# A change to a kernel

A Trainium2 kernel in raw Bass. Each change is traced through the code before it is run; then its result is given, and at the end why.

## The inputs

From the reference program:

~~~python
kernel_name = 'mk_lm_tower_d1_tok_ids1024_r4_4e2a29'
~~~

The reference program's inputs, by name, type and shape:

~~~text
x: int32 [4, 512]
L0_tok_weight: float32 [256, 50257]
L0_tok_bias: float32 [256]
L0_attn_x_r: float32 [1, 1, 256]
L0_attn_x_w: float32 [1, 1, 256]
L0_attn_x_k: float32 [1, 1, 256]
L0_attn_x_v: float32 [1, 1, 256]
L0_attn_x_a: float32 [1, 1, 256]
L0_attn_x_g: float32 [1, 1, 256]
L0_attn_w0: float32 [1, 1, 256]
L0_attn_w1: float32 [256, 64]
L0_attn_w2: float32 [64, 256]
L0_attn_a0: float32 [1, 1, 256]
L0_attn_a1: float32 [256, 64]
L0_attn_a2: float32 [64, 256]
L0_attn_v0: float32 [1, 1, 256]
L0_attn_v1: float32 [256, 32]
L0_attn_v2: float32 [32, 256]
L0_attn_g1: float32 [256, 128]
L0_attn_g2: float32 [128, 256]
L0_attn_k_k: float32 [1, 1, 256]
L0_attn_k_a: float32 [1, 1, 256]
L0_attn_r_k: float32 [4, 64]
L0_attn_Wr: float32 [256, 256]
L0_attn_Wk: float32 [256, 256]
L0_attn_Wv: float32 [256, 256]
L0_attn_Wo: float32 [256, 256]
L0_attn_ln_w: float32 [256]
L0_attn_ln_b: float32 [256]
L0_ffn_w_red: float32 [256, 16]
L0_ffn_wg: float32 [8, 16]
L0_ffn_W1: float32 [8, 256, 512]
L0_ffn_b1: float32 [8, 512]
L0_ffn_W2: float32 [8, 512, 256]
L0_ffn_b2: float32 [8, 256]
~~~

## The kernel

This version passes the check below. Parts that the changes do not touch are left out, as marked.

~~~python
import functools
from contextlib import ExitStack
import concourse.bass as bass
from concourse import mybir
F32 = mybir.dt.float32
U32 = mybir.dt.uint32
ALU = mybir.AluOpType
ACT = mybir.ActivationFunctionType
AX = mybir.AxisListType
B, T, C = 4, 512, 256
H, HS = 4, 64
L = 32
TILES = T // L
CH = 2
SLABS = TILES // CH
BLK = CH * B
NT = BLK * L
# ... lines 18 to 20 left out
E, HID, G = 8, 512, 16
HC = HID // 128
# ... lines 23 to 29 stand in the diff
LN_EPS, GN_EPS, KEY_LEAST = 1e-5, 0.00064, 1e-24
ORDER = """E.norm:3 E.turn:3 E.fold:3 E.mean:3
Q.X0:0 F.xn:2 P.norm:1 O.red:-1 Q.T0:0 P.v:1 Q.X1:0 P.lv:1 Q.T1:0 P.lwa:1 F.xT:2 O.yn:-1 N.st:-2
# ... lines 33 to 46 stand in the diff
    steps = [(step[:step.index(":")], int(step[step.index(":") + 1:])) for step in ORDER]
    least, most = min(ahead for _, ahead in steps), max(ahead for _, ahead in steps)
    for turn in range(-most, SLABS - 1):
        for step, ahead in steps:
            if 0 <= turn + ahead < SLABS:
                yield step, turn + ahead
    for step in LAST:
        yield step[:step.index(":")], int(step[step.index(":") + 1:])
def build(nc, table, tokens, tok_bias, consts, W, w1, w2, a1, a2, v1, v2, g1, g2, w_red, wg, W1, W2, b2, kept, out):
    ctx = ExitStack()
    with ctx:
        def sem(name):
            return ctx.enter_context(nc.semaphore(name))
        at = [0]
        WORDS = 52000
        arena = ctx.enter_context(nc.sbuf_tensor("arena", [128, WORDS], F32))
        def carve(*dims):
            n = 1
            for d in dims:
                n *= d
            flat = arena[:, at[0]:at[0] + n]
            at[0] += n
            assert at[0] <= WORDS, at[0]
            if len(dims) == 1:
                return flat
            names = "abcdef"[:len(dims)]
            return flat.rearrange(f"p ({' '.join(names)}) -> p {' '.join(names)}",
                                  **{k: d for k, d in zip(names[:-1], dims[:-1])})
        res = xn2 = carve(TILES, C)
        cst = {}
# ... lines 77 to 83 left out
        ln_w, ln_b = cst["ln_rows"][:, 0:C], cst["ln_rows"][:, C:2 * C]
# ... lines 85 to 88 left out
        stdev2, rstd2, less_mean2 = carve(TILES), carve(TILES), carve(TILES)
        eps_ln, eps_gn, lift = carve(1), carve(1), carve(1)
# ... lines 91 to 100 stand in the diff
        xT = carve(2, CH + 1, B * L)
        xx = carve(2, NT).rearrange("p a (b t) -> p a b t", b=BLK)
        mix = [carve(2, NT) for _ in range(3)]
# ... lines 104 to 117 left out
        ysq, yn, z = carve(CH, C), carve(CH, C), carve(CH, C)
        yvar, yrs = carve(UN), carve(UN)
        zT = carve(2, NT)
        attn_end = at[0]
        woT = carve(2, 2, 128)
        from_x, std1, low_x = carve(TILES, E), carve(TILES), carve(NT)
        W2_sb = carve(E * HC * C)
        b2_sb = carve(E * C)
# ... lines 126 to 144 stand in the diff
        x_sT = [carve(2, 128) for _ in range(2)]
        h_pre = [carve(HC, 128) for _ in range(2)]
        hT = [carve(HC, 128) for _ in range(2)]
        o_b, o_s = ([carve(C) for _ in range(2)] for _ in range(2))
        ps = ctx.enter_context(nc.psum_tensor("ps", [128, 8, 512], F32))
        names = """wg_sum wg_inv fold_ps fold_ok route_ps top_ok route consts_in bias_in wk_in wr_in weights_in ids_in rows_in0 rows_in1 rows_in zeroed m_half w_half s_half biased res_ok stats1_ok
        mom1_ok sd1_ok rstd1_ok lessm_ok xn_ok xT_ps xT_carry xT_ok xx_ok mix_ok k_ps kk_ok sq_ok r_ps v_ps v_ok lv_ps lv_ok
        vd_ok lwa_ps la_ok vga_ps a_ok t1_ok vg_ok vs_ok v2_ok wup_ps sig_ok lg_ps g_ps g_ok cum_ps invp_ok nrm_ps nmax_ok
        lnk_ok key_ok rk_ok ar_ok rt_ps rt_ok kP_ok bP_ok tokk_ps tokk_ok tokb_ps tokb_ok vsum_ok vmean_ok vc_ok rtv_ok
# ... lines 154 to 160 stand in the diff
        block = ctx.enter_context(nc.Block())
        def after(engine, name, n, most=None):
            if n > 0:
                engine.wait_ge(s[name], n if most is None else min(n, most))
        def quarter(b):
            return slice(L * b, L * b + L)
        def half(e):
# ... lines 168 to 174 left out
        def flat(x):
            return x.rearrange("p a b -> p (a b)")
# ... lines 177 to 179 left out
        def _(sp):
# ... lines 181 to 186 left out
            sp.dma_start(w_sb["v"], W[2]).then_inc(s["weights_in"], 16)
            for dst, src in ((v1_sb, v1), (w1_sb, w1), (a1_sb, a1), (g1_sb, g1)):
                sp.dma_start(dst, src[:, :, :]).then_inc(s["weights_in"], 16)
            for dst, src, rows in ((w2_sb, w2, 65), (a2_sb, a2, 128), (v2_sb, v2, 33), (g2_sb, g2, 128)):
                sp.dma_start(dst[0:rows, :], src[:, :]).then_inc(s["weights_in"], 16)
            sp.dma_start(wo_sb[:, :, 0:C], W[3]).then_inc(s["weights_in"], 16)
            sp.wait_ge(s["zero_ok"], 1)
            sp.dma_start(kept[0:1, :].rearrange("r (w x) -> r w x", w=2), zero_row[0:1, :].unsqueeze(1).broadcast_to([1, 2, C])).then_inc(s["trash_in"], 16)
            def keep(i):
                of = kept[1 + i * CH * 128:1 + (i + 1) * CH * 128, :].rearrange("(c p) (w x) -> p c w x", p=128, w=2)
# ... lines 197 to 203 stand in the diff
            sp.dma_start(b2_sb, b2[:, :]).then_inc(s["b2_in"], 16)
            for i in range(SLABS):
                keep(i)
            def load_w(q):
                if q >= WB:
                    sp.wait_ge(s["pre_ok"], q - WB + 1)
                e = sp.value_load(owner[0:1, q:q + 1], min_val=0, max_val=E - 1)
                sp.dma_start(W1_s[q % WB], W1[bass.ds(e, 1)].rearrange("e p x -> (e p) x")).then_inc(s[f"w1_in{q % WB}"], 16)
            sp.wait_ge(s["owner_u"], 1)
# ... lines 213 to 217 left out
        def _(pool):
# ... lines 219 to 227 left out
            def emit(step, i):
                n, par = i + 1, i % 2
                if step == "F.stats":
                    pool.wait_ge(s["biased"], n)
                    rows = res[:, i * CH:(i + 1) * CH, :]
                    P.tensor_tensor(rows, rows, bias_rows.unsqueeze(1).broadcast_to([128, CH, C]), ALU.add).then_inc(s["res_ok"], 1)
                elif step == "P.lv":
                    pool.wait_ge(s["v_ok"], n)
                    P.tensor_tensor(v2nd, v, v, ALU.subtract).then_inc(s["vd_ok"], 1)
                elif step == "P.vga":
                    pool.wait_ge(s["vg_ok"], n)
                    pool.wait_ge(s["vd_ok"], n)
                    P.tensor_tensor(v2nd, v2nd, vgate, ALU.mult).then_inc(s["vs_ok"], 1)
                    pool.wait_ge(s["vs_ok"], n)
                    P.tensor_tensor(v2nd, v2nd, v, ALU.add).then_inc(s["v2_ok"], 1)
                elif step == "P.g":
                    P.tensor_tensor(gw[par], gate, ln_w.unsqueeze(1).broadcast_to([128, CH, C]), ALU.mult)
                elif step == "P.vc":
                    pool.wait_ge(s["vmean_ok"], n)
                    P.tensor_tensor(per_unit(vc[par]), per_unit(v2nd), vmean.unsqueeze(2).broadcast_to([128, UN, HS]), ALU.subtract).then_inc(s["vc_ok"], 1)
                elif step == "P.q":
                    pool.wait_ge(s["rt_ok"], n)
                    P.tensor_tensor(per_unit(rtv), per_unit(v2nd), rt.unsqueeze(2).broadcast_to([128, UN, HS]), ALU.mult).then_inc(s["rtv_ok"], 1)
                    pool.wait_ge(s["rtv_ok"], n)
                    P.tensor_tensor(rtv, rtv, ln_b.unsqueeze(1).broadcast_to([128, CH, C]), ALU.add).then_inc(s["rtvb_ok"], 1)
                    pool.wait_ge(s["rtvb_ok"], n)
                    pool.wait_ge(s["g_ok"], n)
                    last = P.tensor_tensor(qg[par], rtv, gate, ALU.mult)
                    if i == SLABS - 1:
                        last.then_inc(s["qg_ok"], 1)
                elif step == "O.yn" and i < SLABS - 1:
                    pool.wait_ge(s["yn_ok"], n)
# ... lines 260 to 265 stand in the diff
                pool.indirect_dma_start(out=x_s[q % XB].rearrange("p w x -> p (w x)"), out_offset=None, in_=kept[:, :],
                                        in_offset=bass.IndirectOffsetOnAxis(ap=rows_u[:, q:q + 1], axis=0)
                                        ).then_inc(s[f"xs_in{q % XB}"], 16)
            pool.wait_ge(s["trash_in"], 16)
            pool.wait_ge(s["xn2_kept"], 16 * SLABS)
# ... lines 271 to 277 stand in the diff
                    fetch(q + XB)
                pool.indirect_dma_start(out=out[:, :], out_offset=bass.IndirectOffsetOnAxis(ap=out_u[:, q:q + 1], axis=0),
                                        in_=o_s[q % 2], in_offset=None).then_inc(s[f"o_out{q % 2}"], 16)
        @block.scalar
        def _(act):
            A = nc.scalar
# ... lines 284 to 289 stand in the diff
                    act.wait_ge(s["mom1_ok"], n)
                    A.activation(stdev[:, 0:CH], moments[:, 0:CH, 1], ACT.Ln, bias=eps_ln).then_inc(s["sd1_ok"], 1)
                    act.wait_ge(s["sd1_ok"], n)
                    A.activation(std1[:, i * CH:(i + 1) * CH], stdev[:, 0:CH], ACT.Exp, scale=0.5)
                    A.activation(rstd[:, 0:CH], stdev[:, 0:CH], ACT.Exp, scale=-0.5).then_inc(s["rstd1_ok"], 1)
# ... lines 295 to 390 left out
                elif step == "O.red":
                    act.wait_ge(s["yvar_ok"], n)
                    A.activation(yrs, yvar, ACT.Ln, scale=1.0 / HS, bias=eps_gn).then_inc(s["lny_ok"], 1)
                    act.wait_ge(s["lny_ok"], n)
                    A.activation(yrs, yrs, ACT.Exp, scale=-0.5).then_inc(s["yrs_ok"], 1)
                elif step == "N.rs":
                    rows = slice(i * CH, (i + 1) * CH)
                    act.wait_ge(s["mom2_ok"], n)
                    A.activation(stdev2[:, rows], moments2[:, rows, 1], ACT.Ln, bias=eps_ln).then_inc(s["sd2_ok"], 1)
                    act.wait_ge(s["sd2_ok"], n)
# ... lines 401 to 410 stand in the diff
                    act.wait_ge(s["wg_inv"], 1)
                    A.activation(wgs[0:E, 2:3], wgs[0:E, 1:2], ACT.Exp, scale=-0.5).then_inc(s["wg_inv"], 1)
                elif step == "E.turn" and i == 0:
                    act.wait_ge(s["fold_ps"], 1)
                    A.copy(wgT[0:G, :], ps[0:G, 4, 0:E]).then_inc(s["fold_ok"], 1)
                elif step == "E.fold" and i == 0:
                    act.wait_ge(s["fold_ps"], 2)
                    A.copy(flat(wl), ps[:, 4, 2 * E:4 * E]).then_inc(s["fold_ok"], 1)
                elif step == "E.out" and i == 0:
                    act.wait_ge(s["fold_ps"], 4)
                    A.copy(woT.rearrange("p a b x -> p (a b x)"), ps[:, 4, :]).then_inc(s["fold_ok"], 1)
                    act.wait_ge(s["fold_ps"], 5)
                    A.copy(wo_sb[:, :, C:C + E], ps[:, 6, 0:2 * E].rearrange("p (a e) -> p a e", a=2)).then_inc(s["fold_ok"], 1)
                elif step == "O.zT":
                    act.wait_ge(s["zT_ps"], n)
# ... lines 426 to 433 stand in the diff
                act.wait_ge(s["xsT_ps"], q + 1)
                if q >= 2:
                    act.wait_ge(s["h_ps"], q - 1)
                nc.scalar.copy(x_sT[b], ps[:, b, 0:256].rearrange("p (a t) -> p a t", a=2)).then_inc(s["xsT_ok"], 1)
            def gelu_h(q):
# ... lines 439 to 446 stand in the diff
                if q + 1 < SORTED:
                    gelu_h(q + 1)
        @block.vector
        def _(dve):
            V = nc.vector
            V.memset(zero_row, 0.0).then_inc(s["zero_ok"], 1)
# ... lines 453 to 459 stand in the diff
            V.memset(less_least, -KEY_LEAST)
# ... lines 461 to 470 left out
            V.tensor_scalar(less_k_a, head_of["k_a"], -1.0, 1.0, ALU.mult, ALU.add).then_inc(s["zeroed"], 1)
# ... lines 472 to 477 stand in the diff
                                                  scalar=mixed_by[MIXES[j]][:, p:p + 1],
# ... lines 479 to 481 left out
            def emit(step, i):
                n, par = i + 1, i % 2
                t_m, u_m = tu[par][:, 0], tu[par][:, 1]
                if step == "F.stats":
                    dve.wait_ge(*((s["rows_in"], 16 * (TILES - 2 * CH)) if i > 1 else (s[f"rows_in{i}"], 16 * CH)))
                    V.tensor_tensor(xn, res[:, i * CH:(i + 1) * CH, :], bias_rows.unsqueeze(1).broadcast_to([128, CH, C]), ALU.add).then_inc(s["biased"], 1)
# ... lines 488 to 590 left out
                    V.tensor_tensor(state_by, ps_state, state_by, ALU.add).then_inc(s["s_ok0"], 1)
# ... lines 592 to 600 left out
                elif step == "O.yn":
                    dve.wait_ge(s["yrs_ok"], n)
                    V.scalar_tensor_tensor(out=per_unit(yn), in0=ps[:, 5, :].rearrange("p (u x) -> p u x", u=UN), scalar=1.0,
                                           in1=yrs.unsqueeze(2).broadcast_to([128, UN, HS]), op0=ALU.mult, op1=ALU.mult).then_inc(s["yn_ok"], 1)
                    if i == SLABS - 1:
                        dve.wait_ge(s["yn_ok"], n)
                        dve.wait_ge(s["qg_ok"], 1)
                        V.tensor_tensor(yn, yn, gw[par], ALU.mult).then_inc(s["yg_ok"], 1)
                        dve.wait_ge(s["yg_ok"], n)
# ... lines 610 to 623 stand in the diff
                    dve.wait_ge(s["slab_ok"], n)
# ... lines 625 to 631 left out
                elif step == "N.lm":
                    rows = slice(i * CH, (i + 1) * CH)
# ... lines 634 to 636 left out
                elif step == "R.M":
                    j, first, past = CHOICES[i]
                    rows = slice(first, past)
# ... lines 640 to 648 left out
                    V.tensor_copy(topf[:, rows], topi[:, rows, 0]).then_inc(s["top_ok"], 1)
# ... lines 650 to 655 stand in the diff
                    dve.wait_ge(s["wg_sum"], 1)
                    V.reduce_sum(wgs[0:E, 0:1], wgsq[0:E, :], axis=AX.X).then_inc(s["wg_sum"], 1)
# ... lines 658 to 662 left out
                elif step == "E.mean" and i == 0:
                    dve.wait_ge(s["fold_ps"], 3)
                    V.scalar_tensor_tensor(out=wl, in0=ps[:, 5, 0:E].unsqueeze(1).broadcast_to([128, 2, E]), scalar=-1.0 / C, in1=wl,
# ... lines 666 to 731 stand in the diff
                V.tensor_tensor(h_pre[b], ps[:, 2 + b, :].rearrange("p (m t) -> p m t", m=HC),
                                W1_s[q % WB][:, 2 * HID:2 * HID + HC].unsqueeze(2).broadcast_to([128, HC, 128]), ALU.add).then_inc(s["pre_ok"], 1)
            def result(q):
# ... lines 735 to 737 left out
                V.tensor_tensor(o_b[b], ps[:, 6 + b, 0:C], b2_sb[:, bass.ds(e * C, C)], ALU.add).then_inc(s["ob_ok"], 1)
                dve.wait_ge(s["ob_ok"], q + 1)
                if q >= 2:
                    dve.wait_ge(s[f"o_out{b}"], 16 * (q // 2))
# ... lines 742 to 748 stand in the diff
# ... lines 749 to 751 left out
        def _(pe):
            pe.wait_ge(s["consts_in"], 16)
            pe.wait_ge(s["zeroed"], 1)
# ... lines 755 to 760 stand in the diff
                        last = mul(pair(ps[:, bank, :], h2), w[:, kt, h2 * 128:(h2 + 1) * 128], src[:, kt, :], start=kt == 0, stop=kt == 1)
# ... lines 762 to 776 left out
            def emit(step, i):
# ... lines 778 to 1097 left out
                elif step == "E.out" and i == 0:
# ... lines 1099 to 1105 left out
                    for kt in range(2):
# ... lines 1107 to 1135 stand in the diff
                pe.wait_ge(s[f"xs_in{q % XB}"], 16 * (q // XB + 1))
# ... lines 1137 to 1171 left out
def kernel(**inputs):
# ... lines 1173 to 1176 left out
    P = "L0_attn_"
    def two(w):
        return np.ascontiguousarray(w.reshape(2, 128, -1).transpose(1, 0, 2))
    row = np.arange(128)
# ... lines 1181 to 1189 left out
    made = {
# ... lines 1191 to 1197 left out
        "tile_rows": np.broadcast_to(128 * np.arange(TILES, dtype=f), (128, TILES)),
        "tile_no": np.broadcast_to(np.arange(SORTED, dtype=f), (128, SORTED)),
        "slots": np.broadcast_to(np.arange(128, dtype=f), (128, 128)),
        "spare_no": (1 + TILES * 128 + row[:, None] + 128 * np.arange(SORTED)[None, :]).astype(f),
        "row_no": (1 + row[:, None] + 128 * np.arange(TILES)[None, :]).astype(f),
        "iota": np.broadcast_to(np.arange(E, dtype=f), (128, E)),
# ... lines 1204 to 1209 stand in the diff
        "table": np.ascontiguousarray(a["L0_tok_weight"].T),
        "tokens": np.ascontiguousarray(a["x"].reshape(B, TILES, L).transpose(0, 2, 1).reshape(128, TILES)).view(np.uint32),
# ... lines 1212 to 1232 left out
~~~

## The check

Each version is built for the chip and then run in the instruction-level simulator with its race detector on. The run must end, and the outputs must be finite and agree with the reference within bounds. A version can fail by a data race, a semaphore race, a deadlock, NaN or inf, wrong values, a read of memory that it has not written, or a refusal by the build. The simulator fills memory that was never written with NaN and refuses most reads of bytes that still belong to an earlier tile. The race detector takes semaphore waits and drains, with what follows from them, as order. Queue order serves between TensorE's matmuls and transposes, except in the row-tile case below; on another engine it does not order a compute instruction's write after an earlier compute instruction's read, whatever the distance. It also counts as data races, when nothing orders them, two engines on one PSUM bank and 32-partition quadrant, reads included; two matmuls from different row tiles of one tiling mode into one bank and quadrant; and two Pool instructions in which different Q7 cores both read or both write the same 16 partitions, the cores being counted from each operand's start partition. A wait on an engine's compute instruction covers its earlier compute instructions. Most reads of SBUF or PSUM bytes last written under another tensor's name are refused, padding included.

## Change 1, to the kernel above

~~~diff
--- before.py
+++ after.py
@@ -23,7 +23,7 @@
 FT = 4
 FN = FT * 128
 WB, XB = 4, 8
-ROUTE = """scan_t more start tiles end base passed start2 place place2 place3 place_int slot_int slot base_no of_tile owner owner2 esum score spare""".split()
+ROUTE = """scan start place place2 rank rank_int slot_int slot blk ej esum_0 score_0 tot_b place_b more place2_b tiles rank_b end rank_int_b base slot_int_b both slot_b both2 blk_b sel_1 ej_b sel_2 passed owner owner2 esum score spare""".split()
 SORTED = TILES + E - 1
 DECAY = -0.6065306597126334
 LIFT, LN2 = 20, 0.6931471805599453
@@ -33,14 +33,17 @@
 Q.X2:0 P.vga:1 F.xx:2 Q.T2:0 P.key:1 P.wup:1 Q.W0:0 O.zT:-1 P.lg:1 E.out:1 N.rs:-2 Q.X3:0 P.cum:1 P.vc:1 N.lm:-2 P.decay:1 N.xn:-2
 Q.T3:0 P.rt:1 Q.A0:0 P.kP:1 P.ar:1 P.tokk:1 P.bP:1 Q.S0:0 P.k:2 P.M:1 F.stats:3 F.rstd:3 P.q:1 O.out:-1
 Q.W1:0 P.g:1 O.add:-1 Q.A1:0 P.tokb:1 P.masks:1 Q.S1:0 O.sq:0 P.r:2 """.split()
-LAST = """Q.X0:7 O.red:6 O.yn:6 Q.T0:7 N.st:5 Q.X1:7 N.rs:5 N.lm:5 Q.T1:7 O.zT:6 N.xn:5 Q.X2:7 Q.T2:7 Q.W0:7 O.out:6 O.add:6 Q.X3:7 N.st:6 Q.T3:7 N.rs:6 N.lm:6
-Q.A0:7 R.M:5 Q.S0:7 Q.W1:7 R.M:6 Q.A1:7 Q.S1:7 O.sq:7 N.xn:6 O.red:7 O.yn:7 O.zT:7 O.out:7 R.M:7 O.add:7 N.st:7 N.rs:7 N.lm:7 N.xn:7""".split()
+LAST = """Q.X0:7 U.1a:7 O.red:6 O.yn:6 Q.T0:7 U.2b:7 N.st:5 Q.X1:7 O.zT:6 N.rs:5 N.lm:5 R.M:5 Q.T1:7 N.xn:5 O.half:6 Q.X2:7 O.out:6 Q.T2:7 O.add:6 Q.W0:7 R.M:6 N.st:6
+Q.X3:7 R.P:7 N.rs:6 N.lm:6 Q.T3:7 U.1f:7 Q.A0:7 R.A:7 R.E:7 U.1g:7 Q.S0:7 U.1h:7 R.F:7 R.G0:7 Q.W1:7 R.G1:7 R.S0:7 Q.A1:7 R.G2:7 R.S1:7 Q.S1:7 O.sq:7 O.red:7 R.G3:7 R.S2:7
+R.S3:7 O.yn:7 N.xn:6 O.zT:7 U.1p:7 O.out:7 R.M:7 O.add:7 N.st:7 N.rs:7""".split()
+GROUPS = [(0, 4), (4, 8), (8, 12), (12, 14), (14, 16)]
+EARLIER = 14
 CHOICES = {5: (0, 0, 12), 6: (1, 12, 14), 7: (2, 14, 16)}
 MIXES = ["x_k", "x_r", "x_v", "x_w", "x_a", "x_g"]
 HEADED = ["k_k", "k_a", "a0"]
 CONSTS = [("ident", 128), ("ones_bd", 128), ("tri", B * SL), ("within", 2 * L), ("pairs", L), ("eye", L), ("low", 4 * L), ("iota", E),
           ("before", 128), ("tile_rows", TILES), ("tile_no", SORTED), ("slots", 128), ("row_no", TILES), ("spare_no", SORTED), ("mixes", 2 * len(MIXES)), ("headed", 2 * len(HEADED)), ("r_k_of", H),
-          ("ln_rows", 2 * C)]
+          ("ln_rows", 2 * C), ("expert_of", E), ("tile_less", SORTED)]
 def routed(step):
     return ROUTE.index(step) + 1
 def turns():
@@ -91,10 +94,10 @@
         ids = carve(TILES).bitcast(U32)
         zero_row = carve(C)
         ident = cst["ident"]
+        wo_sb = carve(2, C + E)
         shared = at[0]
         bias_rows = carve(C)
         w_sb = {k: carve(2, C) for k in "rkv"}
-        wo_sb = carve(2, C + E)
         w1_sb, a1_sb, v1_sb, g1_sb = carve(2, 64), carve(2, 64), carve(2, 32), carve(2, 128)
         w2_sb, a2_sb, v2_sb, g2_sb = carve(C), carve(C), carve(C), carve(C)
         xn = carve(CH, C)
@@ -126,19 +129,22 @@
         wred_sb, wl = carve(2 * 128), carve(2, E)
         wg_sb, wgn, wgsq, wgT, wgs = carve(G), carve(G), carve(G), carve(E), carve(3)
         logits, ex, onehot = carve(TILES, E), carve(TILES, E), carve(TILES, E)
-        ones_sb, keep_e = carve(128), carve(E * TILES)
+        ones_sb, keep_e = carve(128), carve(E * EARLIER)
         top, topf = carve(TILES, E), carve(TILES)
         topi = carve(TILES, E).bitcast(U32)
         at[0] = shared
         esum, score = carve(TILES), carve(TILES)
-        upto_t, start_t = carve(E, TILES), carve(E, TILES)
-        more, tiles_e, end_e, base_e = carve(E, TILES), carve(E), carve(E), carve(E)
-        place_e, place_f, slot_f, first_f = carve(TILES, E), carve(TILES), carve(TILES), carve(TILES)
+        upto_t, start_t = carve(E, EARLIER), carve(E, EARLIER)
+        more, tiles_e, bounds, total_e = carve(E, TILES), carve(E), carve(2, E), carve(E)
+        base_e, end_e = bounds[:, 0], bounds[:, 1]
+        both, bound_of = carve(2, E), carve(2)
+        place_e, place_f, slot_f, block_f, place_of = carve(TILES, E), carve(TILES), carve(TILES), carve(TILES), carve(TILES)
         place_u, slot_u = carve(TILES).bitcast(U32), carve(TILES).bitcast(U32)
         passed, owner_f = carve(SORTED, E), carve(SORTED)
         owner = carve(SORTED).bitcast(U32)
-        at_slot = carve(TILES, 128)
-        of_tile, wanted = carve(TILES, SORTED), carve(TILES, 2, SORTED)
+        wanted, at_slot, row_at, score_at = (carve(TILES, 128) for _ in range(4))
+        by_place, chosen, chosen_2 = carve(2, 128), carve(SORTED), carve(SORTED)
+        xn_last = carve(CH, C)
         rows_u, out_u, row_score, spare_f = carve(SORTED).bitcast(U32), carve(SORTED).bitcast(U32), carve(SORTED), carve(SORTED)
         W1_s = [carve(2 * HID + HC) for _ in range(WB)]
         x_s = [carve(2, C) for _ in range(XB)]
@@ -154,7 +160,7 @@
         rtvb_ok m_ps nb_ok t0_ok u_ok x_ps x_ok t_ps t_ok w_ps w_ok sa_ps sa_ok s_ps y_ps s_ok0 s_sum s_ok1 ysq_ok yvar_ok
         lny_ok yrs_ok yn_ok yg_ok z_ok zT_ps zT_ok o_ps slab_ok zero_ok ffn_in b2_in w2_in stats2_ok mom2_ok sd2_ok rstd2_ok
         lessm2_ok xn2_ok wgn_ok qg_ok
-        logits_ok onehot_ok dif_ok exp_ok ffn_set trash_in res_kept xn2_kept wanted_ok slot_ok
+        logits_ok onehot_ok dif_ok exp_ok ffn_set trash_in res_kept xn2_kept lz_ps mask_ok row_ok score_ok lt_ok sel_ok
         lists_ok owner_u w1_in0 w1_in1 w1_in2 w1_in3 xs_in0 xs_in1 xs_in2 xs_in3 xs_in4 xs_in5 xs_in6 xs_in7 xsT_ps xsT_ok h_ps pre_ok act_ok o2_ps ob_ok o2_ok
         o_out0 o_out1""".split()
         s = {n: sem(n) for n in names}
@@ -197,7 +203,7 @@
                 sp.wait_ge(s["slab_ok"], i + 1)
                 sp.dma_start(of[:, :, 1, :], res[:, i * CH:(i + 1) * CH, :]).then_inc(s["res_kept"], 16)
                 sp.wait_ge(s["xn2_ok"], i + 1)
-                sp.dma_start(of[:, :, 0, :], xn2[:, i * CH:(i + 1) * CH, :]).then_inc(s["xn2_kept"], 16)
+                sp.dma_start(of[:, :, 0, :], xn_last if i == SLABS - 1 else xn2[:, i * CH:(i + 1) * CH, :]).then_inc(s["xn2_kept"], 16)
             sp.wait_ge(s["rows_in1"], 16 * CH)
             for e in range(E):
                 sp.dma_start(W2_sb[:, e * HC * C:(e + 1) * HC * C], W2[e]).then_inc(s["w2_in"], 16)
@@ -260,6 +266,12 @@
                     P.tensor_tensor(yn, yn, gw[par], ALU.mult).then_inc(s["yg_ok"], 1)
                     pool.wait_ge(s["yg_ok"], n)
                     P.tensor_tensor(z, yn, qg[par], ALU.add).then_inc(s["z_ok"], 1)
+                elif step[:3] == "R.G":
+                    g = int(step[3:])
+                    first, past = GROUPS[g]
+                    pool.wait_ge(s["mask_ok"], g + 1)
+                    P.tensor_tensor(row_at[:, first:past], at_slot[:, first:past], cst["row_no"][:, first:past].unsqueeze(2).broadcast_to([128, past - first, 128]),
+                                    ALU.mult).then_inc(s["row_ok"], 1)
             for step, i in turns():
                 emit(step, i)
             def fetch(q):
@@ -271,7 +283,7 @@
             pool.wait_ge(s["lists_ok"], 1)
             for q in range(XB):
                 fetch(q)
-            pool.wait_ge(s["lists_ok"], 3)
+            pool.wait_ge(s["lists_ok"], 2)
             for q in range(SORTED):
                 pool.wait_ge(s["o2_ok"], q + 1)
                 if q + XB < SORTED:
@@ -284,6 +296,13 @@
             A.preload_act_table_set("natural_log_exp_and_others")
             act.wait_ge(s["zeroed"], 2)
             act.wait_ge(s["consts_in"], 16)
+            def scored(g):
+                first, past = GROUPS[g]
+                act.wait_ge(s["route"], routed("score" if g == 4 else "score_0"))
+                act.wait_ge(s["mask_ok"], g + 1)
+                for t in range(first, past):
+                    last = A.activation(score_at[:, t], at_slot[:, t], ACT.Identity, scale=score[:, t:t + 1])
+                last.then_inc(s["score_ok"], 1)
             def emit(step, i):
                 n, par = i + 1, i % 2
                 if step == "F.rstd":
@@ -401,10 +420,18 @@
                     A.activation(rstd2[:, rows], stdev2[:, rows], ACT.Exp, scale=-0.5).then_inc(s["rstd2_ok"], 1)
                 elif step == "N.xn":
                     act.wait_ge(s["lessm2_ok"], n)
-                    act.wait_ge(s["res_kept"], 16 * n)
+                    if i < SLABS - 1:
+                        act.wait_ge(s["res_kept"], 16 * n)
+                    else:
+                        act.wait_ge(s["res_ok"], n)
                     for t in range(i * CH, (i + 1) * CH):
-                        last = A.activation(xn2[:, t, :], res[:, t, :], ACT.Identity, scale=rstd2[:, t:t + 1], bias=less_mean2[:, t:t + 1])
+                        last = A.activation(xn_last[:, t - i * CH, :] if i == SLABS - 1 else xn2[:, t, :], res[:, t, :], ACT.Identity, scale=rstd2[:, t:t + 1], bias=less_mean2[:, t:t + 1])
                     last.then_inc(s["xn2_ok"], 1)
+                elif step == "R.E":
+                    act.wait_ge(s["dif_ok"], 2)
+                    A.activation(ex[:, 0:EARLIER], ex[:, 0:EARLIER], ACT.Exp).then_inc(s["exp_ok"], 1)
+                elif step[:3] == "R.G":
+                    scored(int(step[3:]))
                 elif step == "E.norm" and i == 0:
                     act.wait_ge(s["wg_sum"], 3)
                     A.activation(wgs[0:E, 1:2], wgs[0:E, 1:2], ACT.Ln).then_inc(s["wg_inv"], 1)
@@ -426,8 +453,14 @@
                     A.copy(flat(zT), ps[:, 0 if i >= SLABS - 2 else 7, :]).then_inc(s["zT_ok"], 1)
             for step, i in turns():
                 emit(step, i)
-            act.wait_ge(s["dif_ok"], 2)
-            A.activation(ex, ex, ACT.Exp).then_inc(s["exp_ok"], 1)
+            emit("N.xn", SLABS - 1)
+            act.wait_ge(s["dif_ok"], 4)
+            A.activation(ex[:, EARLIER:], ex[:, EARLIER:], ACT.Exp).then_inc(s["exp_ok"], 1)
+            act.wait_ge(s["route_ps"], 3)
+            A.copy(by_place[:, 0], ps[:, 1, C:C + 128]).then_inc(s["lt_ok"], 1)
+            scored(4)
+            act.wait_ge(s["route_ps"], 5)
+            A.copy(by_place[:, 1], ps[:, 2, 0:128]).then_inc(s["lt_ok"], 1)
             A.preload_act_table_set("gelu_and_others")
             def copy_x(q):
                 b = q % 2
@@ -439,8 +472,8 @@
                 act.wait_ge(s["pre_ok"], q + 1)
                 nc.scalar.activation(hT[q % 2], h_pre[q % 2], ACT.Gelu).then_inc(s["act_ok"], 1)
             copy_x(0)
+            copy_x(1)
             gelu_h(0)
-            copy_x(1)
             for q in range(SORTED):
                 if q + 2 < SORTED:
                     copy_x(q + 2)
@@ -453,7 +486,7 @@
             V.memset(ones_sb, 1.0)
             V.memset(keep_e, 1.0).then_inc(s["ffn_set"], 1)
             dve.wait_ge(s["ffn_set"], 1)
-            V.memset(keep_e.rearrange("p (e t) -> p e t", t=TILES)[:, :, 0:1], 0.0).then_inc(s["ffn_set"], 1)
+            V.memset(keep_e.rearrange("p (e t) -> p e t", t=EARLIER)[:, :, 0:1], 0.0).then_inc(s["ffn_set"], 1)
             V.memset(eps_ln, LN_EPS)
             V.memset(eps_gn, GN_EPS)
             V.memset(lift, 0.5 * LIFT * LN2)
@@ -472,6 +505,14 @@
             dve.wait_ge(s["bias_in"], 16)
             state_by = state.rearrange("p (b e) h i -> p e b (h i)", e=2)
             ps_state = ps[:, 6:8, 0:C].rearrange("p e (b x) -> p e b x", b=2)
+            def wanted_by(g):
+                first, past = GROUPS[g]
+                V.scalar_tensor_tensor(out=wanted[:, first:past], in0=cst["slots"].unsqueeze(1).broadcast_to([128, past - first, 128]), scalar=128.0,
+                                       in1=place_of[:, first:past].unsqueeze(2).broadcast_to([128, past - first, 128]), op0=ALU.mult, op1=ALU.is_equal)
+            def slots_by(g):
+                first, past = GROUPS[g]
+                return V.tensor_tensor(at_slot[:, first:past], cst["slots"].unsqueeze(1).broadcast_to([128, past - first, 128]),
+                                       slot_f[:, first:past].unsqueeze(2).broadcast_to([128, past - first, 128]), ALU.is_equal)
             def mixed(j):
                 for p in range(2):
                     last = V.scalar_tensor_tensor(out=mix[j % 3][:, p, :], in0=xx[:, p].rearrange("p b t -> p (b t)"),
@@ -610,14 +651,19 @@
                         V.tensor_tensor(z, yn, qg[par], ALU.add).then_inc(s["z_ok"], 1)
                 elif step == "O.out":
                     rows = slice(i * CH, (i + 1) * CH)
-                    at = 2 if i >= SLABS - 2 else 6
                     dve.wait_ge(s["rt_ok"], n)
-                    dve.wait_ge(s["o_ps"], n)
-                    V.tensor_tensor(logits[:, rows, :], ps[:, at:at + CH, C:C + E], from_x[:, rows, :], ALU.add).then_inc(s["logits_ok"], 1)
+                    if i == SLABS - 1:
+                        dve.wait_ge(s["lz_ps"], 1)
+                        made = ps[:, 4, 0:CH * E].rearrange("p (t e) -> p t e", e=E)
+                    else:
+                        dve.wait_ge(s["o_ps"], n)
+                        at = 2 if i == SLABS - 2 else 6
+                        made = ps[:, at:at + CH, C:C + E]
+                    V.tensor_tensor(logits[:, rows, :], made, from_x[:, rows, :], ALU.add).then_inc(s["logits_ok"], 1)
                 elif step == "O.add":
                     dve.wait_ge(s["res_ok"], n)
                     dve.wait_ge(s["o_ps"], n)
-                    at = 2 if i >= SLABS - 2 else 6
+                    at = 2 if i == SLABS - 2 else 6
                     rows = res[:, i * CH:(i + 1) * CH, :]
                     V.tensor_tensor(rows, ps[:, at:at + CH, 0:C], rows, ALU.add).then_inc(s["slab_ok"], 1)
                 elif step == "N.st":
@@ -650,6 +696,52 @@
                     dve.wait_ge(s["top_ok"], 3 * j + 3)
                     V.tensor_tensor(onehot[:, rows, :], cst["iota"].unsqueeze(1).broadcast_to([128, past - first, E]),
                                     topf[:, rows].unsqueeze(2).broadcast_to([128, past - first, E]), ALU.is_equal).then_inc(s["onehot_ok"], 1)
+                elif step == "R.A":
+                    dve.wait_ge(s["route_ps"], 1)
+                    dve.wait_ge(s["ffn_set"], 2)
+                    dve.wait_ge(s["res_ok"], SLABS)
+                    dve.wait_ge(s["g_ok"], SLABS)
+                    dve.wait_ge(s["tokb_ok"], SLABS)
+                    rows = slice(0, EARLIER)
+                    counts = ps[:, 1, EARLIER * E:2 * EARLIER * E]
+                    V.tensor_tensor_scan(upto_t.rearrange("p e t -> p (e t)"), keep_e, counts, 0.0, ALU.mult, ALU.add).then_inc(s["route"], 1)
+                    dve.wait_ge(s["route"], routed("scan"))
+                    V.tensor_tensor(start_t, upto_t, counts.rearrange("p (e t) -> p e t", e=E), ALU.subtract).then_inc(s["route"], 1)
+                    dve.wait_ge(s["route"], routed("start"))
+                    V.tensor_tensor(place_e[:, rows], ps[:, 1, 0:EARLIER * E].rearrange("p (t e) -> p t e", e=E), start_t.rearrange("p e t -> p t e"),
+                                    ALU.add).then_inc(s["route"], 1)
+                    dve.wait_ge(s["route"], routed("place"))
+                    V.tensor_tensor(place_e[:, rows], place_e[:, rows], onehot[:, rows], ALU.mult).then_inc(s["route"], 1)
+                    dve.wait_ge(s["route"], routed("place2"))
+                    V.reduce_sum(place_f[:, rows], place_e[:, rows], axis=AX.X).then_inc(s["route"], 1)
+                    dve.wait_ge(s["route"], routed("rank"))
+                    V.tensor_copy(place_u[:, rows], place_f[:, rows]).then_inc(s["route"], 1)
+                    dve.wait_ge(s["route"], routed("rank_int"))
+                    V.tensor_scalar(slot_u[:, rows], place_u[:, rows], 127, None, ALU.bitwise_and).then_inc(s["route"], 1)
+                    dve.wait_ge(s["route"], routed("slot_int"))
+                    V.tensor_copy(slot_f[:, rows], slot_u[:, rows]).then_inc(s["route"], 1)
+                    dve.wait_ge(s["route"], routed("slot"))
+                    V.tensor_tensor(block_f[:, rows], place_f[:, rows], slot_f[:, rows], ALU.subtract).then_inc(s["route"], 1)
+                    dve.wait_ge(s["route"], routed("blk"))
+                    V.scalar_tensor_tensor(out=place_of[:, rows], in0=topf[:, rows], scalar=128.0 * TILES, in1=block_f[:, rows], op0=ALU.mult,
+                                           op1=ALU.add).then_inc(s["route"], 1)
+                elif step == "R.E":
+                    rows = slice(0, EARLIER)
+                    dve.wait_ge(s["rstd2_ok"], SLABS - 1)
+                    V.tensor_tensor(ex[:, rows], logits[:, rows], top[:, rows, 0:1].broadcast_to([128, EARLIER, E]), ALU.subtract).then_inc(s["dif_ok"], 1)
+                    dve.wait_ge(s["dif_ok"], 1)
+                    V.tensor_tensor(ex[:, rows], ex[:, rows], rstd2[:, rows].unsqueeze(2).broadcast_to([128, EARLIER, E]), ALU.mult).then_inc(s["dif_ok"], 1)
+                elif step == "R.F":
+                    rows = slice(0, EARLIER)
+                    dve.wait_ge(s["exp_ok"], 1)
+                    V.reduce_sum(esum[:, rows], ex[:, rows], axis=AX.X).then_inc(s["route"], 1)
+                    dve.wait_ge(s["route"], routed("esum_0"))
+                    V.reciprocal(score[:, rows], esum[:, rows]).then_inc(s["route"], 1)
+                elif step[:3] == "R.G":
+                    g = int(step[3:])
+                    dve.wait_ge(s["route"], routed("ej"))
+                    wanted_by(g)
+                    slots_by(g).then_inc(s["mask_ok"], 1)
                 elif step == "E.norm" and i == 0:
                     dve.wait_ge(s["ffn_in"], 32)
                     V.tensor_tensor(wgsq[0:E, :], wg_sb[0:E, :], wg_sb[0:E, :], ALU.mult).then_inc(s["wg_sum"], 1)
@@ -666,66 +758,75 @@
                                            op0=ALU.mult, op1=ALU.add).then_inc(s["fold_ok"], 1)
             for step, i in turns():
                 emit(step, i)
-            V.tensor_tensor(ex, logits, top[:, :, 0:1].broadcast_to([128, TILES, E]), ALU.subtract).then_inc(s["dif_ok"], 1)
-            dve.wait_ge(s["dif_ok"], 1)
-            V.tensor_tensor(ex, ex, rstd2.unsqueeze(2).broadcast_to([128, TILES, E]), ALU.mult).then_inc(s["dif_ok"], 1)
-            dve.wait_ge(s["ffn_set"], 2)
-            dve.wait_ge(s["route_ps"], 1)
-            V.tensor_tensor_scan(upto_t.rearrange("p e t -> p (e t)"), keep_e, ps[:, 4, 128:256], 0.0, ALU.mult, ALU.add).then_inc(s["route"], 1)
-            dve.wait_ge(s["route"], routed("scan_t"))
-            V.tensor_tensor(more, cst["tile_rows"].unsqueeze(1).broadcast_to([128, E, TILES]),
-                            upto_t[:, :, TILES - 1:TILES].broadcast_to([128, E, TILES]), ALU.is_lt).then_inc(s["route"], 1)
-            V.tensor_tensor(start_t, upto_t, ps[:, 4, 128:256].rearrange("p (e t) -> p e t", e=E), ALU.subtract).then_inc(s["route"], 1)
-            dve.wait_ge(s["route"], routed("more"))
+            def done(step):
+                dve.wait_ge(s["route"], routed(step))
+            late = slice(EARLIER, TILES)
+            last_count = upto_t[:, :, EARLIER - 1]
+            dve.wait_ge(s["route_ps"], 2)
+            V.tensor_tensor(total_e, ps[:, 3, CH * E:CH * E + E], last_count, ALU.add).then_inc(s["route"], 1)
+            V.tensor_tensor(place_e[:, late], ps[:, 3, 0:CH * E].rearrange("p (t e) -> p t e", e=E), last_count.unsqueeze(1).broadcast_to([128, CH, E]),
+                            ALU.add).then_inc(s["route"], 1)
+            emit("N.lm", SLABS - 1)
+            done("tot_b")
+            V.tensor_tensor(more, cst["tile_rows"].unsqueeze(1).broadcast_to([128, E, TILES]), total_e.unsqueeze(2).broadcast_to([128, E, TILES]),
+                            ALU.is_lt).then_inc(s["route"], 1)
+            done("place_b")
+            V.tensor_tensor(place_e[:, late], place_e[:, late], onehot[:, late], ALU.mult).then_inc(s["route"], 1)
+            V.tensor_tensor(ex[:, late], logits[:, late], top[:, late, 0:1].broadcast_to([128, CH, E]), ALU.subtract).then_inc(s["dif_ok"], 1)
+            done("more")
             V.reduce_sum(tiles_e, more, axis=AX.X).then_inc(s["route"], 1)
-            dve.wait_ge(s["route"], routed("tiles"))
+            done("place2_b")
+            V.reduce_sum(place_f[:, late], place_e[:, late], axis=AX.X).then_inc(s["route"], 1)
+            dve.wait_ge(s["dif_ok"], 3)
+            V.tensor_tensor(ex[:, late], ex[:, late], rstd2[:, late].unsqueeze(2).broadcast_to([128, CH, E]), ALU.mult).then_inc(s["dif_ok"], 1)
+            done("tiles")
             V.tensor_tensor_scan(end_e, ones_sb[:, 0:E], tiles_e, 0.0, ALU.mult, ALU.add).then_inc(s["route"], 1)
-            dve.wait_ge(s["route"], routed("end"))
+            done("rank_b")
+            V.tensor_copy(place_u[:, late], place_f[:, late]).then_inc(s["route"], 1)
+            done("end")
             V.tensor_tensor(base_e, end_e, tiles_e, ALU.subtract).then_inc(s["route"], 1)
+            done("rank_int_b")
+            V.tensor_scalar(slot_u[:, late], place_u[:, late], 127, None, ALU.bitwise_and).then_inc(s["route"], 1)
+            done("base")
+            V.tensor_tensor(both, bounds, cst["expert_of"].unsqueeze(1).broadcast_to([128, 2, E]), ALU.mult).then_inc(s["route"], 1)
+            done("slot_int_b")
+            V.tensor_copy(slot_f[:, late], slot_u[:, late]).then_inc(s["route"], 1)
+            done("both")
+            V.reduce_sum(bound_of, both, axis=AX.X).then_inc(s["route"], 1)
+            done("slot_b")
+            V.tensor_tensor(block_f[:, late], place_f[:, late], slot_f[:, late], ALU.subtract).then_inc(s["route"], 1)
+            done("both2")
+            V.tensor_tensor(chosen, cst["tile_less"], bound_of[:, 0:1].broadcast_to([128, SORTED]), ALU.is_equal).then_inc(s["route"], 1)
+            done("blk_b")
+            V.scalar_tensor_tensor(out=place_of[:, late], in0=topf[:, late], scalar=128.0 * TILES, in1=block_f[:, late], op0=ALU.mult,
+                                   op1=ALU.add).then_inc(s["route"], 1)
+            V.tensor_tensor(chosen_2, cst["tile_no"], bound_of[:, 1:2].broadcast_to([128, SORTED]), ALU.is_lt).then_inc(s["route"], 1)
+            slots_by(4).then_inc(s["mask_ok"], 1)
+            done("ej_b")
+            wanted_by(4)
+            dve.wait_ge(s["mask_ok"], 5)
+            V.tensor_tensor(row_at[:, late], at_slot[:, late], cst["row_no"][:, late].unsqueeze(2).broadcast_to([128, CH, 128]), ALU.mult).then_inc(s["mask_ok"], 1)
+            done("sel_2")
+            V.tensor_tensor(chosen, chosen, chosen_2, ALU.mult).then_inc(s["sel_ok"], 1)
             V.tensor_tensor(passed, end_e.unsqueeze(1).broadcast_to([128, SORTED, E]),
                             cst["tile_no"].unsqueeze(2).broadcast_to([128, SORTED, E]), ALU.is_le).then_inc(s["route"], 1)
-            dve.wait_ge(s["route"], routed("base"))
-            V.scalar_tensor_tensor(out=start_t, in0=base_e.unsqueeze(2).broadcast_to([128, E, TILES]), scalar=128.0, in1=start_t,
-                                   op0=ALU.mult, op1=ALU.add).then_inc(s["route"], 1)
-            dve.wait_ge(s["route"], routed("start2"))
-            V.tensor_tensor(place_e, ps[:, 4, 0:128].rearrange("p (t e) -> p t e", e=E), start_t.rearrange("p e t -> p t e"),
-                            ALU.add).then_inc(s["route"], 1)
-            dve.wait_ge(s["route"], routed("place"))
-            V.tensor_tensor(place_e, place_e, onehot, ALU.mult).then_inc(s["route"], 1)
-            dve.wait_ge(s["route"], routed("place2"))
-            V.reduce_sum(place_f, place_e, axis=AX.X).then_inc(s["route"], 1)
-            dve.wait_ge(s["route"], routed("place3"))
-            V.tensor_copy(place_u, place_f).then_inc(s["route"], 1)
-            dve.wait_ge(s["route"], routed("place_int"))
-            V.tensor_scalar(slot_u, place_u, 127, None, ALU.bitwise_and).then_inc(s["route"], 1)
-            dve.wait_ge(s["route"], routed("slot_int"))
-            V.tensor_copy(slot_f, slot_u).then_inc(s["route"], 1)
-            dve.wait_ge(s["route"], routed("slot"))
-            V.tensor_tensor(first_f, place_f, slot_f, ALU.subtract).then_inc(s["route"], 1)
-            dve.wait_ge(s["route"], routed("base_no"))
-            V.scalar_tensor_tensor(out=of_tile, in0=cst["tile_no"].unsqueeze(1).broadcast_to([128, TILES, SORTED]), scalar=128.0,
-                                   in1=first_f.unsqueeze(2).broadcast_to([128, TILES, SORTED]), op0=ALU.mult, op1=ALU.is_equal).then_inc(s["route"], 1)
+            done("passed")
             V.reduce_sum(owner_f, passed, axis=AX.X).then_inc(s["route"], 1)
-            dve.wait_ge(s["route"], routed("owner"))
+            done("owner")
             V.tensor_scalar(owner_f, owner_f, float(E - 1), None, ALU.min).then_inc(s["route"], 1)
-            dve.wait_ge(s["route"], routed("owner2"))
+            done("owner2")
             V.tensor_copy(owner, owner_f).then_inc(s["owner_u"], 1)
-            dve.wait_ge(s["exp_ok"], 1)
-            V.reduce_sum(esum, ex, axis=AX.X).then_inc(s["route"], 1)
-            V.tensor_tensor(wanted[:, :, 0, :], of_tile, cst["row_no"].unsqueeze(2).broadcast_to([128, TILES, SORTED]), ALU.mult)
-            dve.wait_ge(s["route"], routed("esum"))
-            V.reciprocal(score, esum).then_inc(s["route"], 1)
-            dve.wait_ge(s["route"], routed("score"))
-            V.tensor_tensor(wanted[:, :, 1, :], of_tile, score.unsqueeze(2).broadcast_to([128, TILES, SORTED]), ALU.mult).then_inc(s["wanted_ok"], 1)
-            for t in range(0, TILES, FT):
-                V.tensor_tensor(at_slot[:, t:t + FT, :], cst["slots"].unsqueeze(1).broadcast_to([128, FT, 128]),
-                                slot_f[:, t:t + FT].unsqueeze(2).broadcast_to([128, FT, 128]), ALU.is_equal).then_inc(s["slot_ok"], 1)
-            dve.wait_ge(s["route_ps"], 2)
+            dve.wait_ge(s["exp_ok"], 2)
+            V.reduce_sum(esum[:, late], ex[:, late], axis=AX.X).then_inc(s["route"], 1)
+            done("esum")
+            V.reciprocal(score[:, late], esum[:, late]).then_inc(s["route"], 1)
+            dve.wait_ge(s["route_ps"], 4)
             V.tensor_copy(rows_u, ps[:, 5, 0:SORTED]).then_inc(s["lists_ok"], 1)
-            V.tensor_copy(row_score, ps[:, 5, SORTED:2 * SORTED]).then_inc(s["lists_ok"], 1)
             V.scalar_tensor_tensor(out=spare_f, in0=ps[:, 5, 0:SORTED], scalar=0.0, in1=cst["spare_no"], op0=ALU.is_equal, op1=ALU.mult).then_inc(s["route"], 1)
-            dve.wait_ge(s["route"], routed("spare"))
+            done("spare")
             V.tensor_tensor(out_u, ps[:, 5, 0:SORTED], spare_f, ALU.add).then_inc(s["lists_ok"], 1)
+            dve.wait_ge(s["route_ps"], 6)
+            V.tensor_copy(row_score, ps[:, 4, 0:SORTED]).then_inc(s["lists_ok"], 1)
             def pre(q):
                 b = q % 2
                 dve.wait_ge(s["h_ps"], q + 1)
@@ -742,7 +843,7 @@
                 V.scalar_tensor_tensor(out=o_s[b], in0=o_b[b], scalar=row_score[:, q:q + 1], in1=x_s[q % XB][:, 1, :], op0=ALU.mult,
                                        op1=ALU.add).then_inc(s["o2_ok"], 1)
             dve.wait_ge(s["b2_in"], 16)
-            dve.wait_ge(s["lists_ok"], 2)
+            dve.wait_ge(s["lists_ok"], 3)
             pre(0)
             for q in range(SORTED):
                 if q + 1 < SORTED:
@@ -755,6 +856,20 @@
             mul = functools.partial(nc.tensor.matmul, skip_group_check=True)
             tri_1 = cst["tri"].rearrange("p (b x) -> p b x", b=B)[:, :, 0:L]
             r_k_of = cst["r_k_of"]
+            def unit(n):
+                pe.wait_ge(s["g_ok"], SLABS)
+                for _ in range(n):
+                    mul(ps[:, 0, 0:C], ident, ln_w, start=True, stop=True)
+            def output(at, c):
+                for kt in range(2):
+                    last = mul(ps[:, at + c, 0:C + E], zT[:, kt, c * 128:(c + 1) * 128], wo_sb[:, kt, :], start=kt == 0, stop=kt == 1)
+                return last
+            def places(g):
+                first, past = GROUPS[g]
+                for t in range(first, past):
+                    mul(ps[:, 1, C:C + 128], wanted[:, t], row_at[:, t], start=t == 0, stop=t == TILES - 1)
+                for t in range(first, past):
+                    mul(ps[:, 2, 0:128], wanted[:, t], score_at[:, t], start=t == 0, stop=t == TILES - 1)
             def headed(w, src, bank):
                 for h2 in range(2):
                     for kt in range(2):
@@ -1107,29 +1222,66 @@
                         for p in range(2):
                             last = mul(ps[:, 6, kt * E:(kt + 1) * E], woT[:, p, kt, :], wl[:, p, :], start=p == 0, stop=p == 1)
                     last.then_inc(s["fold_ps"], 1)
+                elif step[:2] == "U.":
+                    unit(int(step[2]))
+                elif step == "R.P":
+                    pe.wait_ge(s["onehot_ok"], 2)
+                    pe.wait_ge(s["tokb_ok"], SLABS)
+                    first = onehot[:, 0:EARLIER]
+                    mul(ps[:, 1, 0:EARLIER * E], cst["before"], first.rearrange("p t e -> p (t e)"), start=True, stop=True)
+                    mul(ps[:, 1, EARLIER * E:2 * EARLIER * E], ones_sb, first.rearrange("p t e -> p e t"), start=True, stop=True).then_inc(s["route_ps"], 1)
+                elif step[:3] == "R.S":
+                    g = int(step[3:])
+                    pe.wait_ge(s["slab_ok"], SLABS - 1)
+                    pe.wait_ge(s["mask_ok"], g + 1)
+                    pe.wait_ge(s["row_ok"], g + 1)
+                    pe.wait_ge(s["score_ok"], g + 1)
+                    places(g)
+                elif step == "O.half":
+                    pe.wait_ge(s["zT_ok"], n)
+                    after(pe, "logits_ok", i)
+                    output(2, 0)
                 elif step == "O.out":
+                    pe.wait_ge(s["zT_ok"], n)
+                    after(pe, "logits_ok", i)
                     if i < SLABS - 2:
-                        after(pe, "s_ok0", i + 2)
-                    if i == SLABS - 1:
-                        pe.wait_ge(s["slab_ok"], i)
-                    pe.wait_ge(s["zT_ok"], n)
-                    at = 2 if i >= SLABS - 2 else 6
-                    for c in range(CH):
-                        for kt in range(2):
-                            last = mul(ps[:, at + c, 0:C + E], zT[:, kt, c * 128:(c + 1) * 128], wo_sb[:, kt, :], start=kt == 0, stop=kt == 1)
+                        pe.wait_ge(s["s_ok0"], i + 2)
+                        output(6, 0)
+                        last = output(6, 1)
+                    elif i == SLABS - 2:
+                        last = output(2, 1)
+                    else:
+                        pe.wait_ge(s["s_ok0"], SLABS)
+                        for c in range(CH):
+                            for kt in range(2):
+                                last = mul(ps[:, 4, c * E:(c + 1) * E], zT[:, kt, c * 128:(c + 1) * 128], wo_sb[:, kt, C:C + E], start=kt == 0, stop=kt == 1)
+                        last.then_inc(s["lz_ps"], 1)
+                        output(6, 0)
+                        last = output(6, 1)
                     last.then_inc(s["o_ps"], 1)
             for step, i in turns():
                 emit(step, i)
             mm = nc.tensor.matmul
             pe.wait_ge(s["onehot_ok"], 3)
-            mm(ps[:, 4, 0:128], cst["before"], onehot.rearrange("p t e -> p (t e)"), start=True, stop=True)
-            mm(ps[:, 4, 128:256], ones_sb, onehot.rearrange("p t e -> p e t"), start=True, stop=True).then_inc(s["route_ps"], 1)
-            pe.wait_ge(s["wanted_ok"], 1)
-            for t in range(TILES):
-                if t % FT == 0:
-                    pe.wait_ge(s["slot_ok"], t // FT + 1)
-                last = mm(ps[:, 5, 0:2 * SORTED], at_slot[:, t, :], flat(wanted[:, t]), start=t == 0, stop=t == TILES - 1)
+            one, two = onehot[:, EARLIER], onehot[:, EARLIER + 1]
+            mul(ps[:, 3, 0:CH * E], cst["before"], onehot[:, EARLIER:].rearrange("p t e -> p (t e)"), start=True, stop=False)
+            mul(ps[:, 3, E:3 * E], ones_sb, one.unsqueeze(1).broadcast_to([128, 2, E]), start=False, stop=False)
+            mul(ps[:, 3, 2 * E:3 * E], ones_sb, two, start=False, stop=True).then_inc(s["route_ps"], 1)
+            unit(6)
+            pe.wait_ge(s["mask_ok"], 6)
+            for t in range(EARLIER, TILES):
+                last = mul(ps[:, 1, C:C + 128], wanted[:, t], row_at[:, t], start=False, stop=t == TILES - 1)
             last.then_inc(s["route_ps"], 1)
+            pe.wait_ge(s["lt_ok"], 1)
+            pe.wait_ge(s["sel_ok"], 1)
+            mm(ps[:, 5, 0:SORTED], by_place[:, 0], chosen, start=True, stop=True).then_inc(s["route_ps"], 1)
+            pe.wait_ge(s["score_ok"], 5)
+            for t in range(EARLIER, TILES):
+                last = mul(ps[:, 2, 0:128], wanted[:, t], score_at[:, t], start=False, stop=t == TILES - 1)
+            last.then_inc(s["route_ps"], 1)
+            pe.wait_ge(s["lt_ok"], 2)
+            mm(ps[:, 4, 0:SORTED], by_place[:, 1], chosen, start=True, stop=True).then_inc(s["route_ps"], 1)
+            unit(6)
             pe.wait_ge(s["w2_in"], 16 * E)
             def up_x(q):
                 b = q % 2
@@ -1204,6 +1356,8 @@
         "mixes": np.concatenate([a[P + v].reshape(2, 128).T for v in MIXES], axis=1),
         "headed": np.concatenate([a[P + v].reshape(2, 128).T for v in HEADED], axis=1),
         "r_k_of": np.concatenate([np.block([[heads[2 * h2][:, None], none], [none, heads[2 * h2 + 1][:, None]]]) for h2 in range(2)], axis=1),
+        "expert_of": (row[:, None] // TILES == np.arange(E)[None, :]).astype(f),
+        "tile_less": (np.arange(SORTED)[None, :] - row[:, None] % TILES).astype(f),
         "ln_rows": np.broadcast_to(np.concatenate([a[P + "ln_w"], a[P + "ln_b"]]), (128, 2 * C)),
     }
     arrays = {
~~~

### Trace

1. The diff, in order.
- ROUTE renames the counted `route` steps.
- LAST interleaves U.*, R.P, R.A, R.E, R.F, R.G*, R.S* and O.half. GROUPS, EARLIER=14 and two constants are added.
- `wo_sb` moves ahead of `shared`. The routing buffers become `place_of`, `wanted`, `at_slot`, `row_at`, `score_at`, `by_place`, `chosen`, `xn_last`.
- Semaphores `lz_ps`, `mask_ok`, `row_ok`, `score_ok`, `lt_ok`, `sel_ok` are added.
- SP stores `xn_last` for slab 7.
- Pool forms `row_at` for groups 0..3, and its last `lists_ok` wait becomes 2.
- ACT gains `scored`, R.E, a special last N.xn and the copies into `by_place`. The order of `copy_x(1)` changes.
- DVE: `keep_e` shrinks, O.out reads bank 4 for slab 7, O.add reads bank 6, and routing splits into an early and a late part.
- PE: `unit` writes bank 0, `output` writes banks 2, 3, 6, 7, `places` writes banks 1 and 2, and the tail uses banks 3, 1, 5, 2, 4.
- The host adds `expert_of` and `tile_less`.

2. `route` counts. R.A increments for scan, start, place, place2, rank, rank_int, slot_int, slot, blk, ej: values 1 to 10. R.F gives esum_0=11 and score_0=12. The tail gives tot_b=13, place_b=14, more=15, place2_b=16, tiles=17, rank_b=18, end=19, rank_int_b=20, base=21, slot_int_b=22, both=23, slot_b=24, both2=25, blk_b=26. Then `chosen` is sel_1=27? The issue order is `chosen` after `done("both2")`, then `place_of` (ej_b=28), then `chosen_2` (sel_2=29). It matches ROUTE. passed=30, owner=31, owner2=32, esum=33, score=34, spare=35 match as well. All increments are on DVE.

3. Could the new waits form a cycle? DVE R.E raises `dif_ok` to 2, ACT R.E raises `exp_ok` to 1, and DVE R.F follows. `mask_ok` goes 1 to 4 in R.G0..3, then 5 at `slots_by(4)` and 6 at the late `row_at`. PE R.S0..3 wait on g+1 of mask, row and score; DVE, Pool and ACT supply them from R.Gg, which LAST places before R.Sg. In the tail `dif_ok` 4 precedes `exp_ok` 2. `route_ps` 3 leads to `lt_ok` 1; `lt_ok` 1 with `sel_ok` 1 gives `route_ps` 4. `score` and `mask_ok` 5 give `score_ok` 5, then `route_ps` 5, `lt_ok` 2, `route_ps` 6, `lists_ok` 3. DVE waits for `route_ps` 4 only after issuing `score`. No cycle stands in the printed lines.

4. Long accumulation in banks 1 and 2. R.P writes bank 1 columns 0:224 with two starts; columns 256:384 open at t=0 in R.S0, later. The PSUM page of the Trainium skill says a start clears bits over the whole bank and quadrant, so another start in bank 1 before t=15 would break the sum. The printed tail puts its other starts in banks 3, 5, 4 and 0. Bank 2 takes `output(2, 0)` for slab 6, which R.S follows by waiting `slab_ok` >= 7. Whether slab 7's left-out steps start in bank 1 cannot be settled from printed lines.

5. DVE R.A reads bank 1 and R.S0 writes bank 1. PE needs `mask_ok` 1, which DVE raises after `route` ej, after the scan and place reads. Ordered.

6. Late ranks in bank 3. The first matmul writes columns 0:16 with start. The second adds to 8:16 and overwrites 16:24, whose bits are clear. The third adds tile 15 to 16:24. Tile 15 gets the count of tile 14, and the total gets both. The arithmetic holds. Bank 3's previous reader, O.add of slab 6, finished before R.S.

7. Selection. `by_place[k, m]` is the row for place code k and slot m, with k = 16·expert + block. `tile_less` equals q − k%16, compared with base of the expert, and q < end limits it. The matmul by_place.T @ chosen gives slot by tile. In `wanted_by`, slots·128 against 2048·expert + block·128 gives the same k. Correct.

8. Slab 7 logits. PE waits `s_ok0` >= 8, writes bank 4 columns 0:16 and increments `lz_ps`; DVE reads `ps[:, 4, 0:16]` after `lz_ps` 1. Banks 6 and 7 are written next and read by O.add after `o_ps` 8. The late N.xn writes `xn_last`, so it waits for `res_ok` rather than `res_kept`, since `res` is no longer overwritten. Ordered by those waits.

9. Overlay at `shared`. `wo_sb` is still read by O.out of slab 7 and now lies outside. `esum`, `score`, `upto_t`, `start_t` fill the 256 words of `bias_rows`, whose last readers are covered by `res_ok` 8. R.A also waits `g_ok` 8 and `tokb_ok` 8 for the weights. The upper masks lie over buffers whose carves are partly left out, so that overlap is not decided here.

10. `unit` writes `mul(ps[:, 0, 0:C], ident, ln_w, start=True, stop=True)` after only `pe.wait_ge(s["g_ok"], SLABS)`. Who else holds bank 0? ACT's O.zT has `A.copy(flat(zT), ps[:, 0 if i >= SLABS - 2 else 7, :])`, with SLABS=8, so slabs 6 and 7 pass through bank 0, all 512 columns.
- Slab 6: LAST gives U.1a, O.red:6, O.yn:6, U.2b, then O.zT:6. Units precede the transposes on PE's queue. The next PE use of `zT` is O.half:6, which waits `zT_ok` >= 7, so U.1f, U.1g, U.1h come after ACT's copy.
- Slab 7: LAST gives `O.zT:7 U.1p:7 O.out:7`. PE fills bank 0 and raises `zT_ps` to 8, then issues one unit matmul on bank 0 columns 0:256. The wait on `zT_ok` >= 8 stands in O.out:7, after the unit.

11. Does any line order U.1p against ACT's copy for slab 7? `g_ok` 8 was required already by U.1f and by R.A, long before `z_ok` 8, so it says nothing about `zT_ok`. ACT waits `zT_ps` 8 and not the unit. The PE lines of O.zT are left out, but the `zT_ok` wait that protects zT is printed in O.out, behind the unit. So a TensorE write and a ScalarE read meet in one bank, all quadrants, on the same columns, unordered. The PSUM page states that such a pair collides and must be guarded by bank and quadrant. The TensorE page has matmuls complete in program order, which orders the unit after the transposes but not after ACT's read. The overwritten half would also hold `ln_w` in place of zT.

12. The tail `unit(6)` calls follow O.out:7 on PE, hence `zT_ok` 8; both are safe from this.

13. Weighing: the `route` counts, wait chain, late ranks and selection close. Bank 1 during slab 7 and the upper overlay stay open. The U.1p write to bank 0 against ACT's zT copy has no ordering on any schedule, and the detector is expected to report it before output values are compared. The forecast is a data race.

Verdict before the run: it fails with a data race (chance of passing: 7 in 100).

### Result

The version failed with a data race.

~~~text
PsumBankConflict: PSUM bank conflict (core 0): Activation READ(ps) and the earlier PE WRITE(ps) both use PSUM bank 0, partitions 0-31, and nothing orders them: the earlier instruction is PE instruction #5110 and engine Activation is only synchronized with PE instructions through #5109.
Prior Instruction I-8814 :  PE Matmult wait:S[g_ok]>=8 out=[dt.float32@ps_set:[[4096, 128], [1, 256]]] in=[dt.float32@arena_set+5228:[[52000, 128], [1, 256]], dt.float32@arena_set+4096:[[52000, 128], [1, 128]]] start_tensor_calc=True stop_tensor_calc=True tile_size=(128, 128) tile_position=(0, 0) 
Current Instruction I-1596 : ACT TensorCopy wait:S[zT_ps]>=8 out=[dt.float32@arena_set+37872:[[52000, 128], [1, 512]]] in=[dt.float32@ps_set:[[4096, 128], [1, 512]]]  update:S[zT_ok]++1
~~~

## Trying a fix

Steps 10 and 11 found this fault. PE instruction #5110 (I-8814) is the U.1p:7 unit; I-1596 is the slab 7 zT copy, which waits only `zT_ps` >= 8 and is ordered through #5109. The unit must follow `zT_ok` >= 8, and O.out:7 already waits for it.

~~~diff
--- before.py
+++ after.py
@@ -36,5 +36,5 @@
 LAST = """Q.X0:7 U.1a:7 O.red:6 O.yn:6 Q.T0:7 U.2b:7 N.st:5 Q.X1:7 O.zT:6 N.rs:5 N.lm:5 R.M:5 Q.T1:7 N.xn:5 O.half:6 Q.X2:7 O.out:6 Q.T2:7 O.add:6 Q.W0:7 R.M:6 N.st:6
 Q.X3:7 R.P:7 N.rs:6 N.lm:6 Q.T3:7 U.1f:7 Q.A0:7 R.A:7 R.E:7 U.1g:7 Q.S0:7 U.1h:7 R.F:7 R.G0:7 Q.W1:7 R.G1:7 R.S0:7 Q.A1:7 R.G2:7 R.S1:7 Q.S1:7 O.sq:7 O.red:7 R.G3:7 R.S2:7
-R.S3:7 O.yn:7 N.xn:6 O.zT:7 U.1p:7 O.out:7 R.M:7 O.add:7 N.st:7 N.rs:7""".split()
+R.S3:7 O.yn:7 N.xn:6 O.zT:7 O.out:7 U.1p:7 R.M:7 O.add:7 N.st:7 N.rs:7""".split()
 GROUPS = [(0, 4), (4, 8), (8, 12), (12, 14), (14, 16)]
 EARLIER = 14
~~~

The unit now follows O.out:7 on PE, whose `zT_ok` wait covers ACT's read of bank 0. It remains filler work, now before the wait for `onehot_ok` 3. No other engine acts on a U. step, and no semaphore count or carve changes. The earlier units ran before the reported copy without a report. What remains is a second fault in the tail or in the overlay above `shared`, whose later carves are partly left out. Chance of passing: 83 in 100.

The patched version passed the check.

The run confirms that the unit placed behind O.out:7 no longer conflicts with ACT's copy and that no second fault shows; the patched version was not run on a chip. The patch cures the fault with no added wait and keeps every unit. It gives up the filler matmul between the slab 7 transposes and the `zT_ok` wait. That no other engine acts on a U. step rests partly on left-out lines.

## Why change 1 failed

The rule that decides the case is the checker's: two engines on one PSUM bank and quadrant need an order, and the PSUM page of the Trainium skill asks for the same guard. Before the change, LAST had O.out:7 after O.zT:7 with no unit between them, so PE's `zT_ok` wait came before any later work.

A chip could be harmed (not run): overlapping accesses raise `PSUM_COLLISION`, and a unit that lands before the read leaves `ln_w` in columns 0:256 in place of half of zT.

The trace in hindsight. The forecast of the trace was right, and steps 10 and 11 decided it. The overlay sum in step 9 recounts to 16 + 16 + 112 + 112 = 256. Step 10 took the `zT_ps` increment from left-out PE lines, and the message bears it out: ACT's copy waits for `zT_ps` >= 8 and is synchronized with PE only through #5109, the instruction before the unit. Step 6's claim about bank 3's previous reader also rests on left-out slab 7 steps. Steps 4 and 9 left bank 1 and the upper overlay open. The patched version keeps both and passes, so the simulator check settles them there, though not for a chip.

To carry over. When filler matmuls into a PSUM bank are inserted in a schedule, check each insertion point for another engine's pending read or write of that bank in the quadrants that the filler writes, and find the wait for that access's completion ahead of the filler on TensorE. A wait inside the next real step comes too late.
